# A change to a kernel

A Trainium2 kernel in Tile for eight cores. Each change is traced through the code before it is run; then its result is given, and at the end why.

## The inputs

From the reference program:

~~~python
kernel_name = 'mk_adj_resnorm_d2_adj_1024_38a92d'
def setup_float32(seed: int = 0):
    np.random.seed(seed)
    _w = jnp.asarray
    def _rec_inputs():
        import jax
        import jax.numpy as jnp
        _gk = jax.random.key(0)
        x = -0.0003929 + 0.9999 * jax.random.normal(jax.random.fold_in(_gk, 1), (32, 512, 1024), jnp.float32)
        _w = (1.0 + jnp.arange(512, dtype=jnp.float32)) ** -0.5
        _w = _w / _w.mean()
        _pij = jnp.clip(0.0625 * _w[:, None] * _w[None, :], 0.0, 1.0)
        _a = jax.random.uniform(jax.random.fold_in(_gk, 2), (512, 512)) < _pij
        _a = jnp.logical_or(_a, jnp.swapaxes(_a, -1, -2))
        _a = jnp.logical_or(_a, jnp.eye(512, dtype=bool))
        _af = _a.astype(jnp.float32)
        _af = _af * jax.random.uniform(jax.random.fold_in(_gk, 3), (512, 512), jnp.float32, 0.05, 0.198159)
        adj = _af
        return x, adj
    x, adj = _rec_inputs()
    def _L0_gnn_setup():
        import jax, jax.numpy as jnp
        import numpy as np
        NEG_SLOPE = 0.01
        key = jax.random.key(0)
        k1, k2, k3, k4, k5 = jax.random.split(key, 5)
        B, C, N, O = (32, 512, 1024, 512)
        x = jax.random.normal(k1, (B, C, N), dtype=jnp.float32)
        wq = jax.random.normal(k2, (C,), dtype=jnp.float32) * (1.0 / np.sqrt(C))
        wk = jax.random.normal(k3, (C,), dtype=jnp.float32) * (1.0 / np.sqrt(C))
        wm = jax.random.normal(k4, (O, C), dtype=jnp.float32) * (1.0 / np.sqrt(C))
        bm = jax.random.normal(k5, (O,), dtype=jnp.float32) * 0.01
        return {'x': x, 'wq': wq, 'wk': wk, 'wm': wm, 'bm': bm}
    _L0_gnn_all = _L0_gnn_setup()
    _L0_gnn_in = {k: v for k, v in _L0_gnn_all.items() if k in ('wq', 'wk', 'bm', )}
    del _L0_gnn_all
    def _L1_gnn_setup():
        import jax, jax.numpy as jnp
        import numpy as np
        DIM = 199
        K_HOP = 3
        def _khop_support(n, k):
            A = np.eye(n, dtype=np.float64)
            idx = np.arange(n)
            A[idx, (idx + 1) % n] = 1.0
            A[(idx + 1) % n, idx] = 1.0
            S = np.linalg.matrix_power(A, k)
            return (S > 0).astype(np.float32)
        key = jax.random.key(0)
        kx, kk = jax.random.split(key)
        batch, n, f = (256, DIM, 1024)
        x = jax.random.normal(kx, (batch, n, f), dtype=jnp.float32)
        support = jnp.asarray(_khop_support(n, K_HOP))
        limit = float(np.sqrt(6.0 / (n + n)))
        kernel = jax.random.uniform(kk, (n, n), minval=-limit, maxval=limit, dtype=jnp.float32)
        bias = jnp.zeros((f,), dtype=jnp.float32)
        return {'x': x, 'support': support, 'kernel': kernel, 'bias': bias}
    _L1_gnn_all = _L1_gnn_setup()
    _L1_gnn_in = {k: v for k, v in _L1_gnn_all.items() if k in ('bias', )}
    del _L1_gnn_all
    return {
        "x": x,
        "adj": adj,
        "L0_gnn_wq": _L0_gnn_in["wq"],
        "L0_gnn_wk": _L0_gnn_in["wk"],
        "L0_gnn_bm": _L0_gnn_in["bm"],
        "L1_gnn_bias": _L1_gnn_in["bias"],
    }
def setup_inputs():
    return {k: jnp.asarray(v).astype(jnp.bfloat16) for k, v in setup_float32(0).items()}
~~~

## The kernel

This version passes the check below.

~~~python
import concourse.bass as bass
import concourse.tile as tile
from concourse import mybir
from concourse.libnrt import (
    PhysicalAddress,
    get_dma_mask_from_physical,
    logical_to_physical_core_id,
)
from concourse.masks import make_identity
BF = mybir.dt.bfloat16
F32 = mybir.dt.float32
ALU = mybir.AluOpType
ACTF = mybir.ActivationFunctionType
AX = mybir.AxisListType
ET = mybir.EngineType
P = 128
NB = 4
C = 512
N = 1024
CT = C // P
NT = N // P
EPS = 1e-5
SLOPE = 0.01
def input_shard_spec():
    return {"x": (("core_a", "core_b", "hbm"), None, None)}
def kernel(tc, ins, outs):
    nc = tc.nc
    x, adj = ins["x"], ins["adj"]
    wq, wk, bm, bias = ins["L0_gnn_wq"], ins["L0_gnn_wk"], ins["L0_gnn_bm"], ins["L1_gnn_bias"]
    out = outs[0]
    recv = nc.dram_tensor("recv_stage", [NB * CT, 7, P, N], BF, kind="Internal")
    with (
        tc.tile_pool(name="const", bufs=1) as const,
        tc.tile_pool(name="xp", bufs=1) as xp,
        tc.tile_pool(name="wk", bufs=2) as wp,
        tc.tile_pool(name="one", bufs=1) as op,
        tc.tile_pool(name="small", bufs=4) as sp,
        tc.tile_pool(name="psb", bufs=3, space=bass.MemoryType.PSUM) as psb,
        tc.tile_pool(name="psy", bufs=2, space=bass.MemoryType.PSUM) as psy,
        tc.collective(replica_groups=[list(range(8))], shared_outs=[recv[:]], sems=NB * CT) as cc,
    ):
        xs = [xp.tile([P, CT, N], BF, name=f"x{b}") for b in range(NB)]
        adj_sb = const.tile([P, CT, C], BF, name="adj_sb")
        rows = const.tile([12, P], BF, name="rows")
        bias_bf = const.tile([P, N], BF, name="bias_bf")
        nc.sync.dma_start(out=adj_sb[:], in_=adj[:, :].rearrange("(t p) m -> p t m", p=P))
        nc.scalar.dma_start(out=rows[0:4, :], in_=wq[:].rearrange("(t p) -> t p", p=P))
        nc.scalar.dma_start(out=rows[4:8, :], in_=wk[:].rearrange("(t p) -> t p", p=P))
        nc.scalar.dma_start(out=rows[8:12, :], in_=bm[:].rearrange("(t p) -> t p", p=P))
        for b in range(NB):
            nc.sync.dma_start(out=xs[b][:], in_=x[b].rearrange("(t p) n -> p t n", p=P))
        nc.scalar.dma_start(out=bias_bf[:], in_=bias[:].partition_broadcast(P))
        epst = const.tile([P, 1], F32, name="epst")
        nc.vector.memset(epst[:], EPS)
        ident = const.tile([P, P], BF, name="ident")
        make_identity(nc, ident[:])
        wmT = const.tile([P, CT, C], BF, name="wmT")
        for t in range(CT):
            pt = psy.tile([P, C], BF, name="pt", tag="y")
            for o in range(CT):
                nc.tensor.transpose(pt[:, o * P:(o + 1) * P], adj_sb[:, o, t * P:(t + 1) * P], ident[:])
            nc.vector.tensor_copy(wmT[:, t, :], pt[:])
        vt = psy.tile([P, 12], BF, name="vt", tag="y")
        nc.tensor.transpose(vt[:], rows[:], ident[0:12, 0:12])
        wqk = const.tile([P, CT, 2], BF, name="wqk")
        nc.vector.tensor_copy(wqk[:].rearrange("p t j -> p j t"), vt[:, 0:8].rearrange("p (j t) -> p j t", j=2))
        nbm = const.tile([P, CT], F32, name="nbm")
        nc.vector.tensor_scalar(nbm[:], vt[:, 8:12], -1.0, None, ALU.mult)
        w2 = const.tile([P, CT, C], BF, name="w2")
        for t in range(CT):
            nc.vector.tensor_tensor(w2[:, t, :], adj_sb[:, t, :], adj_sb[:, t, :], ALU.mult)
            blk = w2[:, t, t * P:(t + 1) * P]
            nc.vector.tensor_tensor(blk, blk, ident[:], ALU.add)
        ys, wts, dinv, x1s, zst = {}, {}, {}, {}, {}
        def y_stage(b, nts):
            if b not in ys:
                ys[b] = (
                    wp.tile([P, NT, C], BF, name="y"),
                    psy.tile([P, NT, 2], F32, name="qk", tag="qk", bufs=1) if False else None,
                )
            yt = ys[b][0]
            for j in nts:
                py = psy.tile([P, C], F32, name="py", tag="y")
                for t in range(CT):
                    nc.tensor.matmul(py[:], lhsT=xs[b][:, t, j * P:(j + 1) * P], rhs=wmT[:, t, :],
                                     start=(t == 0), stop=(t == CT - 1))
                nc.scalar.activation(yt[:, j, :], py[:], ACTF.Copy, scale=bcol[b][:, j:j + 1])
        bcol, acol, abrow = {}, {}, {}
        def qk_stage(b):
            pq = psy.tile([P, NT, 2], F32, name="pq", tag="y")
            for j in range(NT):
                for t in range(CT):
                    nc.tensor.matmul(pq[:, j, :], lhsT=xs[b][:, t, j * P:(j + 1) * P], rhs=wqk[:, t, :],
                                     start=(t == 0), stop=(t == CT - 1))
            qk = sp.tile([P, NT, 2], F32, name="qk")
            nc.vector.tensor_copy(qk[:], pq[:])
            q, k = qk[:, :, 0], qk[:, :, 1]
            qm = sp.tile([P, 1], BF, name="qm")
            nc.vector.reduce_max(qm[:], q, AX.X)
            pm = psy.tile([P, P], F32, name="pm", tag="y")
            nc.tensor.matmul(pm[:], lhsT=qm[:, 0:1].to_broadcast([P, P]), rhs=ident[:], start=True, stop=True)
            qmax = sp.tile([P, 1], F32, name="qmax")
            nc.vector.reduce_max(qmax[:], pm[:], AX.X)
            s = sp.tile([P, NT], F32, name="s")
            nc.vector.tensor_scalar(s[:], q, qmax[:, 0:1], None, ALU.subtract)
            tp = sp.tile([P, 2, NT], F32, name="tp")
            nc.vector.tensor_scalar(tp[:, 0, :], k, qmax[:, 0:1], 0.0, ALU.add, ALU.min)
            nc.vector.tensor_scalar(tp[:, 1, :], k, qmax[:, 0:1], 0.0, ALU.add, ALU.max)
            ac = sp.tile([P, NT], F32, name="ac")
            bc = sp.tile([P, NT], F32, name="bc")
            nc.scalar.activation(ac[:], s[:], ACTF.Exp, scale=1.0 - SLOPE)
            nc.scalar.activation(bc[:], s[:], ACTF.Exp, scale=SLOPE)
            ab = sp.tile([P, 2, NT], BF, name="ab")
            nc.scalar.activation(ab[:, 0, :], tp[:, 0, :], ACTF.Exp, scale=1.0 - SLOPE)
            nc.scalar.activation(ab[:, 1, :], tp[:, 1, :], ACTF.Exp, scale=-(1.0 - SLOPE))
            bcb = sp.tile([P, NT], BF, name="bcb")
            nc.vector.tensor_copy(bcb[:], bc[:])
            AB = wp.tile([P, 2, N], BF, name="AB")
            for h in range(2):
                pb = psb.tile([P, N], F32, name="pb", tag="big")
                for j in range(NT):
                    nc.tensor.matmul(pb[:, j * P:(j + 1) * P], lhsT=ab[:, h, j:j + 1].to_broadcast([P, P]),
                                     rhs=ident[:], start=True, stop=True)
                nc.scalar.copy(AB[:, h, :], pb[:])
            bcol[b], acol[b], abrow[b] = bc, ac, (AB, bcb)
        def w_stage(b):
            AB, _ = abrow[b]
            wt = op.tile([P, NT, N], BF, name="wt")
            for j in range(NT):
                nc.vector.scalar_tensor_tensor(wt[:, j, :], AB[:, 0, :], acol[b][:, j:j + 1], AB[:, 1, :],
                                               ALU.mult, ALU.max)
            wts[b] = wt
        def d_stage(b):
            _, bcb = abrow[b]
            pd = psb.tile([P, N], F32, name="pd", tag="big")
            for h in range(2):
                for j in range(NT):
                    nc.tensor.matmul(pd[:, h * 512:(h + 1) * 512], lhsT=bcb[:, j:j + 1].to_broadcast([P, P]),
                                     rhs=wts[b][:, j, h * 512:(h + 1) * 512], start=(j == 0), stop=(j == NT - 1))
            di = wp.tile([P, N], F32, name="di")
            nc.vector.reciprocal(di[:], pd[:])
            dinv[b] = di
        def ln_tail(src, sm, dst, on_act):
            nm = sp.tile([P, 1], F32, name="nm")
            nc.vector.tensor_scalar(nm[:], sm[:], -1.0 / N, None, ALU.mult)
            junk = wp.tile([P, N], BF, name="junk")
            sq = sp.tile([P, 1], F32, name="sq")
            nc.scalar.activation(junk[:], src, ACTF.Square, bias=nm[:, 0:1], accum_out=sq[:])
            rs = sp.tile([P, 1], F32, name="rs")
            nc.scalar.activation(rs[:], sq[:], ACTF.Ln, scale=1.0 / N, bias=epst[:, 0:1])
            nc.scalar.activation(rs[:], rs[:], ACTF.Exp, scale=-0.5)
            if on_act:
                nb = sp.tile([P, 1], F32, name="nb")
                nc.vector.tensor_tensor(nb[:], nm[:], rs[:], ALU.mult)
                nc.scalar.activation(dst, src, ACTF.Identity, bias=nb[:, 0:1], scale=rs[:, 0:1])
            else:
                nc.vector.tensor_scalar(dst, src, nm[:, 0:1], rs[:, 0:1], ALU.add, ALU.mult)
        def agg_stage(b, t):
            pa = psb.tile([P, N], F32, name="pa", tag="big")
            for h in range(2):
                for j in range(NT):
                    nc.tensor.matmul(pa[:, h * 512:(h + 1) * 512], lhsT=ys[b][0][:, j, t * P:(t + 1) * P],
                                     rhs=wts[b][:, j, h * 512:(h + 1) * 512], start=(j == 0), stop=(j == NT - 1))
            z = wp.tile([P, N], F32, name="z")
            nc.vector.tensor_tensor(z[:], pa[:], dinv[b][:], ALU.mult)
            zs = sp.tile([P, 1], F32, name="zs")
            nc.vector.scalar_tensor_tensor(z[:], z[:], nbm[:, t:t + 1], xs[b][:, t, :], ALU.max, ALU.add,
                                           accum_out=zs[:])
            if b not in x1s:
                x1s[b] = wp.tile([P, CT, N], BF, name="x1")
            ln_tail(z[:], zs, x1s[b][:, t, :], True)
        def out_stage(b, t):
            po = psb.tile([P, N], F32, name="po", tag="big")
            for h in range(2):
                for j in range(CT):
                    nc.tensor.matmul(po[:, h * 512:(h + 1) * 512], lhsT=w2[:, j, t * P:(t + 1) * P],
                                     rhs=x1s[b][:, j, h * 512:(h + 1) * 512], start=(j == 0), stop=(j == CT - 1))
            u = wp.tile([P, N], F32, name="u")
            us = sp.tile([P, 1], F32, name="us")
            nc.vector.scalar_tensor_tensor(u[:], po[:], 1.0, bias_bf[:], ALU.mult, ALU.add, accum_out=us[:])
            ln_tail(u[:], us, xs[b][:, t, :], False)
        qk_stage(0)
        y_stage(0, range(NT))
        w_stage(0)
        qk_stage(1)
        y_stage(1, range(NT))
        for b in range(NB):
            d_stage(b)
            if b + 2 < NB:
                qk_stage(b + 2)
            for t in range(CT):
                agg_stage(b, t)
                if b >= 1:
                    out_stage(b - 1, t)
                if b + 2 < NB:
                    y_stage(b + 2, range(2 * t, 2 * t + 2))
            if b + 1 < NB:
                w_stage(b + 1)
        for t in range(CT):
            out_stage(NB - 1, t)
        for arm in tc.SwitchCoreId([ET.Pool, ET.SP], n=256):
            rank = arm.logical % 8
            base = arm.logical - rank
            if rank:
                dst = PhysicalAddress.from_phys(logical_to_physical_core_id(base, arm.node_id_4), node_id=arm.node_id_4)
                mask = get_dma_mask_from_physical(arm.pa.phys, dst.phys)
                for b in range(NB):
                    for t in range(CT):
                        k = b * CT + t
                        cc.remote_dma(recv[k, rank - 1], xs[b][:, t, :], remote_sem=cc.sems[k],
                                      pid=dst.pnc, routing_id=dst.rid, dma_engine_mask=mask)
            else:
                total = 0
                for r in range(1, 8):
                    src = logical_to_physical_core_id(base + r, arm.node_id_4)
                    total += get_dma_mask_from_physical(src, arm.pa.phys).bit_count()
                cc.wait_entry_barrier(synchronizes=[recv[:]])
                ov = out.rearrange("(r b) c n -> b r c n", b=NB)
                for b in range(NB):
                    for t in range(CT):
                        k = b * CT + t
                        nc.sync.dma_start(out=ov[b, 0, t * P:(t + 1) * P, :], in_=xs[b][:, t, :])
                        cc.wait_inc(cc.sems[k], total, acquire=[recv[k]])
                        nc.sync.dma_start(out=ov[b, 1:8, t * P:(t + 1) * P, :], in_=recv[k])
~~~

## The check

Each version is built for the chip and then run in the instruction-level simulator with its race detector on. The run must end, and the outputs must be finite and agree with the reference within bounds. A version can fail by a data race, a semaphore race, a deadlock, NaN or inf, wrong values, a read of memory that it has not written, or a refusal by the build. The simulator fills memory that was never written with NaN and refuses most reads of bytes that still belong to an earlier tile. Tile gives a tile its slot at its first write; tiles of one tag take their slots in the order in which the code first writes them, while other ready work may be reordered; a deadlock over slots is found when the kernel is built.

## Change 1, to the kernel above

~~~diff
--- before.py
+++ after.py
@@ -1,3 +1,4 @@
+import contextlib
 import concourse.bass as bass
 import concourse.tile as tile
 from concourse import mybir
@@ -19,6 +20,7 @@
 N = 1024
 CT = C // P
 NT = N // P
+S = 3
 EPS = 1e-5
 SLOPE = 0.01
 def input_shard_spec():
@@ -28,7 +30,6 @@
     x, adj = ins["x"], ins["adj"]
     wq, wk, bm, bias = ins["L0_gnn_wq"], ins["L0_gnn_wk"], ins["L0_gnn_bm"], ins["L1_gnn_bias"]
     out = outs[0]
-    recv = nc.dram_tensor("recv_stage", [NB * CT, 7, P, N], BF, kind="Internal")
     with (
         tc.tile_pool(name="const", bufs=1) as const,
         tc.tile_pool(name="xp", bufs=1) as xp,
@@ -37,8 +38,15 @@
         tc.tile_pool(name="small", bufs=4) as sp,
         tc.tile_pool(name="psb", bufs=3, space=bass.MemoryType.PSUM) as psb,
         tc.tile_pool(name="psy", bufs=2, space=bass.MemoryType.PSUM) as psy,
-        tc.collective(replica_groups=[list(range(8))], shared_outs=[recv[:]], sems=NB * CT) as cc,
+        tc.tile_pool(name="rx", bufs=1) as rx,
+        contextlib.ExitStack() as stack,
     ):
+        slots = [rx.tile([P, 7, N], BF, name=f"slot{i}") for i in range(S)]
+        cc = stack.enter_context(
+            tc.collective(replica_groups=[list(range(8))], shared_outs=[t[:] for t in slots], sems=2 * S)
+        )
+        arrived, freed = cc.sems[:S], cc.sems[S:]
+        nc.scalar.preload_act_table_set("natural_log_exp_and_others")
         xs = [xp.tile([P, CT, N], BF, name=f"x{b}") for b in range(NB)]
         adj_sb = const.tile([P, CT, C], BF, name="adj_sb")
         rows = const.tile([12, P], BF, name="rows")
@@ -125,20 +133,31 @@
             bcol[b], acol[b], abrow[b] = bc, ac, (AB, bcb)
         def w_stage(b):
             AB, _ = abrow[b]
-            wt = op.tile([P, NT, N], BF, name="wt")
+            wt = wp.tile([P, NT, N], BF, name="wt")
             for j in range(NT):
-                nc.vector.scalar_tensor_tensor(wt[:, j, :], AB[:, 0, :], acol[b][:, j:j + 1], AB[:, 1, :],
-                                               ALU.mult, ALU.max)
+                nc.vector.tensor_scalar(wt[:, j, :], AB[:, 0, :], acol[b][:, j:j + 1], None, ALU.mult)
+                nc.vector.tensor_tensor(wt[:, j, :], wt[:, j, :], AB[:, 1, :], ALU.max)
             wts[b] = wt
+        ones32 = const.tile([P, P], BF, name="ones32")
+        nc.vector.memset(ones32[:], 1.0 / 32.0)
         def d_stage(b):
             _, bcb = abrow[b]
             pd = psb.tile([P, N], F32, name="pd", tag="big")
             for h in range(2):
                 for j in range(NT):
-                    nc.tensor.matmul(pd[:, h * 512:(h + 1) * 512], lhsT=bcb[:, j:j + 1].to_broadcast([P, P]),
-                                     rhs=wts[b][:, j, h * 512:(h + 1) * 512], start=(j == 0), stop=(j == NT - 1))
+                    g = 32 * (j % 4)
+                    nc.tensor.matmul(pd[g:g + 32, h * 512:(h + 1) * 512], lhsT=bcb[:, j:j + 1].to_broadcast([P, 32]),
+                                     rhs=wts[b][:, j, h * 512:(h + 1) * 512], start=(j < 4), stop=(j >= 4),
+                                     tile_position=(0, g))
+            db = op.tile([P, N], BF, name="db")
+            nc.scalar.copy(db[:], pd[:])
+            pe = psb.tile([P, N], F32, name="pe", tag="big")
+            for h in range(2):
+                nc.tensor.matmul(pe[:, h * 512:(h + 1) * 512], lhsT=ones32[:], rhs=db[:, h * 512:(h + 1) * 512],
+                                 start=True, stop=True)
             di = wp.tile([P, N], F32, name="di")
-            nc.vector.reciprocal(di[:], pd[:])
+            nc.scalar.activation(di[:], pe[:], ACTF.Ln)
+            nc.scalar.activation(di[:], di[:], ACTF.Exp, scale=-1.0)
             dinv[b] = di
         def ln_tail(src, sm, dst, on_act):
             nm = sp.tile([P, 1], F32, name="nm")
@@ -179,46 +198,57 @@
             us = sp.tile([P, 1], F32, name="us")
             nc.vector.scalar_tensor_tensor(u[:], po[:], 1.0, bias_bf[:], ALU.mult, ALU.add, accum_out=us[:])
             ln_tail(u[:], us, xs[b][:, t, :], False)
+        order = contextlib.ExitStack()
+        order.enter_context(tc.manual_schedule(engines={ET.PE}))
         qk_stage(0)
+        w_stage(0)
         y_stage(0, range(NT))
-        w_stage(0)
-        qk_stage(1)
-        y_stage(1, range(NT))
         for b in range(NB):
+            if b + 1 < NB:
+                qk_stage(b + 1)
             d_stage(b)
-            if b + 2 < NB:
-                qk_stage(b + 2)
             for t in range(CT):
                 agg_stage(b, t)
                 if b >= 1:
                     out_stage(b - 1, t)
-                if b + 2 < NB:
-                    y_stage(b + 2, range(2 * t, 2 * t + 2))
-            if b + 1 < NB:
-                w_stage(b + 1)
+                if b + 1 < NB:
+                    y_stage(b + 1, range(2 * t, 2 * t + 2))
+                if t == 0 and b + 1 < NB:
+                    w_stage(b + 1)
         for t in range(CT):
             out_stage(NB - 1, t)
+        order.close()
+        K = NB * CT
+        ov = out.rearrange("(r b) c n -> b c r n", b=NB)
         for arm in tc.SwitchCoreId([ET.Pool, ET.SP], n=256):
             rank = arm.logical % 8
             base = arm.logical - rank
+            peers = [
+                PhysicalAddress.from_phys(logical_to_physical_core_id(base + r, arm.node_id_4), node_id=arm.node_id_4)
+                for r in range(8)
+            ]
             if rank:
-                dst = PhysicalAddress.from_phys(logical_to_physical_core_id(base, arm.node_id_4), node_id=arm.node_id_4)
+                dst = peers[0]
                 mask = get_dma_mask_from_physical(arm.pa.phys, dst.phys)
-                for b in range(NB):
-                    for t in range(CT):
-                        k = b * CT + t
-                        cc.remote_dma(recv[k, rank - 1], xs[b][:, t, :], remote_sem=cc.sems[k],
-                                      pid=dst.pnc, routing_id=dst.rid, dma_engine_mask=mask)
+                for k in range(K):
+                    b, t = divmod(k, CT)
+                    s = k % S
+                    if k >= S:
+                        cc.wait_inc(freed[s], 1, block_collective=True)
+                    cc.remote_dma(slots[s][:, rank - 1, :], xs[b][:, t, :], remote_sem=arrived[s],
+                                  pid=dst.pnc, routing_id=dst.rid, dma_engine_mask=mask)
             else:
-                total = 0
-                for r in range(1, 8):
-                    src = logical_to_physical_core_id(base + r, arm.node_id_4)
-                    total += get_dma_mask_from_physical(src, arm.pa.phys).bit_count()
-                cc.wait_entry_barrier(synchronizes=[recv[:]])
-                ov = out.rearrange("(r b) c n -> b r c n", b=NB)
-                for b in range(NB):
-                    for t in range(CT):
-                        k = b * CT + t
-                        nc.sync.dma_start(out=ov[b, 0, t * P:(t + 1) * P, :], in_=xs[b][:, t, :])
-                        cc.wait_inc(cc.sems[k], total, acquire=[recv[k]])
-                        nc.sync.dma_start(out=ov[b, 1:8, t * P:(t + 1) * P, :], in_=recv[k])
+                total = sum(get_dma_mask_from_physical(p.phys, arm.pa.phys).bit_count() for p in peers[1:])
+                cc.wait_entry_barrier(synchronizes=[t[:] for t in slots])
+                for k in range(K):
+                    b, t = divmod(k, CT)
+                    s = k % S
+                    rows_ = slice(t * P, (t + 1) * P)
+                    nc.sync.dma_start(out=ov[b, rows_, 0, :], in_=xs[b][:, t, :])
+                    cc.wait_inc(arrived[s], total, acquire=[slots[s][:]])
+                    nc.sync.dma_start(out=ov[b, rows_, 1:8, :], in_=slots[s][:])
+                    if k + S < K:
+                        for p in peers[1:]:
+                            m = get_dma_mask_from_physical(arm.pa.phys, p.phys)
+                            cc.remote_sem_update(freed[s], pid=p.pnc, routing_id=p.rid, dma_engine_mask=m & -m,
+                                                 release=[slots[s][:]])
~~~

### Trace

1. The hunks, in order.
   - `contextlib` is imported and `S = 3` added. `recv` (DRAM, 16 blocks) goes.
   - Pool `rx` holds three SBUF tiles `[P, 7, N]`. `cc` takes them as `shared_outs`, with 6 semaphores split into `arrived` and `freed`. A table preload is added.
   - `w_stage`: `wt` moves from `op` (1 buffer) to `wp` (2), and one fused op becomes two.
   - `ones32` is new. `d_stage` uses four column tiles, a copy to `db`, a second matmul into `pe`, then Ln and Exp.
   - PE gets a manual schedule and the stages are reordered.
   - The gather becomes a three-slot ring with credits.

2. Does SBUF hold it, per partition?
   - `const`: three tiles of 4096, 2048 for the bias, and under 1.5 KiB of small ones, about 15.5 KiB. `xp`: 4 × 8192 = 32 KiB.
   - `wp`, one buffer each: y 8192, AB 4096, wt 16384, di 4096, junk 2048, z 4096, x1 8192, u 4096, which is 51200; two buffers make 100 KiB.
   - `db` is 2 KiB, the small tiles roughly 3 KiB, and `rx` 3 × 14336 = 42 KiB.
   - The sum is near 195 KiB. The Trainium skill's SBUF page gives about 208 KiB usable, so more than 5 KiB remains.
   - PSUM: `psb` 3 × 2 banks plus `psy` 2 × 1 bank is 8 banks. `pe` reuses tag `big`, and the `qk` tile sits behind `if False`.

3. `w_stage`. The first op writes bf16 `AB[:, 0, :]` times the fp32 per-partition scalar `acol`; the second takes the maximum with `AB[:, 1, :]` in place over the same addresses. max(A·ac, B) is unchanged except that the product is rounded to bf16 before the maximum. Rounding is monotone and B is already bf16, so the stored result is equivalent. Both operands are in SBUF and start at partition 0.

4. Do the column tiles in `pd` clear each other's sums?
   - For h=0: j=0 writes partitions 0–31 with start, j=1 writes 32–63, j=3 writes 96–127. j=4 returns to 0–31 without start and with stop; j=7 ends 96–127. h=1 does the same in the next bank.
   - Each quadrant gets exactly one start, then one addition. The skill's PSUM page makes the zero region one bank × the quadrants written, and calls groups in different quadrants independent.
   - `tile_position=(0, g)` matches the output start partition, and K stays 128, so there is one row tile. Different column tiles may share a bank. The lhsT is `[P, 32]`, so M=32 agrees with `pd[g:g+32]`.

5. Is the denominator right? Quadrant q holds, in all 32 rows, the partial over j=q and j=q+4. `ones32` is 1/32, exact in bf16, so the product over 128 rows gives 32·(1/32) times each of four partials: the whole sum over 8 blocks, broadcast to all partitions. All 128 rows of `pd` are written before the copy. `db` in bf16 costs at most about 2^-9 relative per partial, comparable to the other bf16 roundings.

6. Can Ln see zero? `bcb` and `wt` come from exponentials and a maximum, hence positive. The largest q has s near 0, so its weight is near 1, and the A and B terms have opposite exponents, one of which is 1. The sum is at least about one; exp(-ln d) is the reciprocal within table error. `di` is fp32, and in-place ACT use is ordered by Tile. The same two functions already ran in `ln_tail`. The preload's own effect is not printed.

7. Does every read follow its write after the reorder?
   - Before the loop: `qk_stage(0)`, `w_stage(0)`, `y_stage(0)`. `bcol[0]` exists for y, and AB for w.
   - b=0: `qk_stage(1)`, `d_stage(0)` on wt 0, agg(0,0), y(1) blocks 0–1, `w_stage(1)`; t=1..3 fill y(1) blocks 2–7.
   - b=1: `qk_stage(2)`, d(1), then agg(1,t), out(0,t), y(2).
   - b=3: no further qk or y; out(2,t) runs, then out(3,t). All of `x1s[b-1]` is written in the previous iteration.
   - `ones32` is set before any `d_stage` call. `xs[b]` is overwritten only by `out_stage(b, t)`, after its residual and matmul reads.

8. Does a fixed PE order close a slot cycle?
   - y(b+1) takes y(b-1)'s slot, last read by agg(b-1,3), earlier on PE. wt(b+1) takes wt(b-1)'s, likewise.
   - x1(b) takes x1(b-2)'s, last read by out(b-2,3) in iteration b-1. di(b), AB(b+1) and `db` have earlier last readers.
   - `bc`, `ac` and `bcb` have four buffers for four batches.
   - In PSUM, `pq`, `pm`, `py` rotate on two slots and `pb`, `pd`, `pe`, `pa`, `po` on three; each evacuation needs only earlier code-order work. Executing in code order completes, and PE is held to that order.

9. Ring, first trips. Senders push k=0,1,2 into slots 0,1,2. Core 0 waits for `total` on `arrived[0]`, stores slot 0, and signals `freed[0]` with `release=[slots[s][:]]`. The sender's k=3 waits `freed[0]` by 1 with `block_collective=True`, then writes slot 0. `m & -m` leaves one engine bit, which fits the wait of 1.

10. Can different increments meet one wait? An `arrived[0]` increment for k=3 needs that sender's credit, issued after core 0's wait for k=0 and after the store. A second `freed[0]` credit needs k=3 from all seven, this sender included, which has then consumed its first. Neither semaphore runs a round ahead. Middle trip k=7: slot 1, credit from k=4. Last k=15: slot 0, credit from k=12.

11. Do counts balance? Credits go out for k+3<16, k=0..12: 13. Senders wait for k=3..15: 13. None is left over.

12. Is a slot overwritten while being stored? Core 0's store and a sender's remote write carry no mutual order, so the credit must follow the store's completion; `release` over the same slot names that dependency, and the next `acquire` covers the whole slot. The body of the collective calls is not printed. The entry barrier names all three slots. Slot layout is identical on all cores, since allocation precedes the rank switch.

13. Output shapes: `ov[b, rows_, 1:8, :]` is [128, 7, 1024] and equals the slot; rank r fills index r-1, read at r. `rows_` does not clobber `rows`. `stack` is the last context, so the collective closes before `rx`.

14. No fault follows from the printed lines. The riskiest new access is the remote write reusing a slot at k=3, closed by the `freed[s]` wait against `release=[slots[s][:]]`; the quadrant accumulation is closed by `start=(j < 4)`. Residual doubt lies in the unprinted collective calls on SBUF tiles. The version is expected to pass.

Verdict before the run: it passes the check (chance of passing: 77 in 100).

### Result

The version passed the check.

## Why change 1 passed

A near version deadlocked:

~~~text
concourse.bass_interp.DeadlockException: Deadlock detected!
Tile wt_1118 (needed by I-1119, InstTensorScalarPtr from kernel.py::138) is waiting for a slot of tag 'wt' (without tag= or offset=, a tile's tag is its name) of pool 'wk' (bufs=2); all of that tag's slots are held by wt_317, wt_738.
Tile y_593 (needed by I-599, InstActivation from kernel.py::95) is waiting for a slot of tag 'y' (without tag= or offset=, a tile's tag is its name) of pool 'wk' (bufs=2); all of that tag's slots are held by y_268, y_410.
Tile py_638 (needed by I-639, InstMatmult from kernel.py::93) is waiting for a slot of tag 'y' of pool 'psy' (bufs=2); all of that tag's slots are held by py_594, py_600.
[cut]
~~~

From that version to this one:

~~~diff
--- before.py
+++ after.py
@@ -202,20 +202,18 @@
         order.enter_context(tc.manual_schedule(engines={ET.PE}))
         qk_stage(0)
+        w_stage(0)
         y_stage(0, range(NT))
-        w_stage(0)
-        qk_stage(1)
-        y_stage(1, range(NT))
         for b in range(NB):
+            if b + 1 < NB:
+                qk_stage(b + 1)
             d_stage(b)
-            if b + 2 < NB:
-                qk_stage(b + 2)
             for t in range(CT):
                 agg_stage(b, t)
                 if b >= 1:
                     out_stage(b - 1, t)
-                if b + 2 < NB:
-                    y_stage(b + 2, range(2 * t, 2 * t + 2))
-            if b + 1 < NB:
-                w_stage(b + 1)
+                if b + 1 < NB:
+                    y_stage(b + 1, range(2 * t, 2 * t + 2))
+                if t == 0 and b + 1 < NB:
+                    w_stage(b + 1)
         for t in range(CT):
             out_stage(NB - 1, t)
~~~

The place most likely to break is the two-slot `y` tag once `tc.manual_schedule(engines={ET.PE})` fixes the PE order. `y_stage(b + 1, range(2 * t, 2 * t + 2))` keeps it right. In trip b it takes the slot of y(b-1), whose last PE reader, agg(b-1,3), is already earlier in code.

The near version ran `y_stage(b + 2, ...)` after `agg_stage(b, t)` inside trip b. In trip 0, `y_593` (batch 2) needs the slot of `y_268` (batch 0), which is read until agg(0,3). Its activation I-599 therefore waits, and `py_594` and `py_600` keep both `psy` slots. The next `y_stage` matmul, I-639 for `py_638`, stops PE, so agg(0,2) and agg(0,3) behind it never run. `wt_1118` waiting on `wt_317` is likely a consequence, since agg(0,3) also reads `wt_317`.

The earlier passing kernel also ran two batches ahead on two `y` slots. It had no manual PE order, so agg matmuls could go ahead of blocked `y_stage` ones (likely; no run isolates this).

The rule, from the code and the message: on an engine held to code order, a slot's last reader must precede the work that waits for that slot.

On a chip. No chip run of this version is shown, and a pass in the simulator leaves that open.

The trace in hindsight. Step 8 decided it: "y(b+1) takes y(b-1)'s slot, last read by agg(b-1,3), earlier on PE" is exactly the relation that the near version broke. No step about order, slots or credits is false. Step 5's error bound is too small: bf16 keeps 8 significant bits, so rounding to nearest can cost up to about 2^-8 relative, not 2^-9. In step 6, "opposite exponents, one of which is 1" is wrong as worded: both exponents are at most 0 and one of them is 0, so one of the two terms is 1; its conclusion that the sum is at least about one stands.

Recounted: 51200 bytes per `wp` buffer set, 8 PSUM banks, and 13 credits against 13 waits per sender all hold.

Steps 6, 12 and 14 left the preload and the collective calls open. The pass settles them for the checker: the preload is accepted, and the ring on SBUF slots runs without a race. In step 9, "Core 0 waits" is carried by the store that depends on `acquire=`, because `wait_inc` itself holds no engine by default.

To carry over. When a change pins an engine to code order in a software-pipelined kernel, check for each tag that the work needing a new tile does not wait for a slot that only later work on that engine frees, counting the PSUM tiles that blocked evacuations keep.
